# A change to a kernel

A Trainium2 kernel in raw Bass. Each change is traced through the code before it is run; then its result is given, and at the end why.

## The inputs

From the reference program:

~~~python
kernel_name = 'mk_decoder_postln_d1_seqx_r8_faa8b7'
~~~

The reference program's inputs, by name, type and shape:

~~~text
x: float32 [8, 256, 128]
ctx_1024: float32 [8, 256, 128]
L0_attn_ln_w: float32 [128]
L0_attn_ln_b: float32 [128]
L0_attn_W_in: float32 [128, 580]
L0_attn_dt_bias: float32 [4]
L0_attn_A_log: float32 [4]
L0_attn_D: float32 [4]
L0_attn_rms_w: float32 [256]
L0_attn_W_out: float32 [256, 128]
L0_xattn_Wq: float32 [128, 128]
L0_xattn_bq: float32 [128]
L0_xattn_Wk: float32 [128, 128]
L0_xattn_bk: float32 [128]
L0_xattn_Wv: float32 [128, 128]
L0_xattn_bv: float32 [128]
L0_xattn_Wo: float32 [128, 128]
L0_xattn_bo: float32 [128]
L0_ffn_gate_kernel: float32 [128, 8]
L0_ffn_w0: float32 [8, 128, 512]
L0_ffn_w1: float32 [8, 128, 512]
L0_ffn_wo: float32 [8, 512, 128]
~~~

## The kernel

This version passes the check below. Parts that the changes do not touch are left out, as marked.

~~~python
from contextlib import ExitStack
import itertools
import numpy as np
import concourse.bass as bass
from concourse import mybir
F32 = mybir.dt.float32
F32R = mybir.dt.float32r
I32 = mybir.dt.int32
U32 = mybir.dt.uint32
BF16 = mybir.dt.bfloat16
ACT = mybir.ActivationFunctionType
ALU = mybir.AluOpType
AX_X = mybir.AxisListType.X
P = 128
B = 8
S = 256
D = 128
NT = B * S // P
TPS = S // P
DI = 256
NS = 32
NH = 4
HP = DI // NH
ROPE = NS // 2
DZ = 2 * DI + 2 * NS
DIN = DZ + NH
AH = 16
HD = D // AH
# ... lines 29 to 33 left out
NPAIR = PAIRS_B * B
LEAD = 13
NE = 8
FF = 512
FC = FF // P
BANK = 512
TOPK = 2
# ... lines 41 to 49 left out
ROW, ROW_CODE, ROW_WEIGHT = D + 2, D, D + 1
EXPERT_ROWS = T + P
SLOT_ROWS = P + NE * EXPERT_ROWS
W_HEAD, W_REST = 0, 2 * FF
# ... lines 54 to 58 left out
SCALE = 1.0 / float(np.sqrt(np.float32(HD)))
LEADS_IN = 33
FIRST_TILES, FIRST_PACE, PACE = 7, 3, 4
GROUP = 4
TURNED_SUMS = 2
END_TILES, END_BY_ACT = (0, 2, 6, 10, 14, 16), 12
END_LAST = len(END_TILES) - 2
# ... lines 66 to 71 stand in the diff
COLUMN_HALVES = (slice(0, P // 2), slice(P // 2, P))
def columns(*widths):
# ... lines 74 to 76 left out
(W_K, W_V, B_Q, B_K, B_V), N_KV = columns(D, D, 1, 1, D)
# ... lines 78 to 83 left out
        self.engine, self.reached = engine, {}
    def wait_ge(self, sem, value):
        if self.reached.get(id(sem), 0) < value:
            self.engine.wait_ge(sem, value)
            self.reached[id(sem)] = value
class Own:
    def __init__(self, queue, sem):
        self.queue, self.sem, self.n = queue, sem, 0
# ... lines 92 to 96 left out
class Bank:
    def __init__(self, queue):
        self.queue, self.sem, self.value = queue, None, 0
    def freed_at(self, sem, value):
        self.sem, self.value = sem, value
# ... lines 102 to 167 left out
def front_order():
    yield "norm_inputs", 0
    for i in range(NT + 1):
        if i < NT:
# ... lines 172 to 181 stand in the diff
    yield "softplus",
    for g in range(NT // GROUP):
# ... lines 184 to 189 left out
def expert_halves():
    for i in range(SLOT_TILES + DOWN_LAG):
        first, second = [], []
# ... lines 193 to 217 left out
def middle_order():
    piece = whole_pieces = 0
    for n in range(FIRST_STEP, NPAIR):
        quad, odd = divmod(n, 2)
        exps = n if 0 <= n < NPAIR else None
# ... lines 223 to 229 left out
        for stage, lag in (("split_maxima", SPLIT_LAG), ("maxima_out", ROWS_LAG)):
            b, late = divmod(n + LEAD + 1 - lag, PAIRS_B)
            if not late and 1 <= b <= B:
                yield stage, b - 1
        yield from (stage for stage in after_attention(n) if stage[0] in READY)
        weighed = quad - 1
        if 0 <= weighed < NPAIR // 2:
            yield "weigh", weighed, odd
            if odd and weighed % GR == GR // 2 - 1:
# ... lines 239 to 244 stand in the diff
        elif n >= LAST_MIXER + 6 and piece + whole_pieces < PIECES + NE:
            if (n - LAST_MIXER) % 3 == 2:
                yield "load_down", whole_pieces
                whole_pieces += 1
            else:
                yield "split_weights", piece
                if W_RING <= piece + 2 < PIECES:
# ... lines 252 to 258 stand in the diff
        if n in UNREAD_IN_MIX:
            yield "unread_in_mix", UNREAD_IN_MIX[n]
# ... lines 261 to 268 left out
SUMS_MM, CS_T = 1, 2
USED, SELECTED, ADDRESSED = 6, 7, 8
# ... lines 271 to 277 stand in the diff
    "r2 ln2_var ln2_in ln2 x2 x2_t x2T rows_x2 gate_mm logit ge topped chosen rank_mm counted w_hi w_lo "
    "xg_t xT_hi xT_lo up_mm sil hid turn_mm hsT down_mm y_add "
    "end_var end_in end_scaled end_ln out_act out_dve"
).split()
ARRIVALS = (
    "rows0 rows1 rows2 rows3 ctx_g0 ctx_g1 w_first w_kv w_rest init_dram cs_out cs0 cs1 cs2 cs3 kw0 kw1 kr0 kr1 kr2 kr3 qw0 qw1 "
# ... lines 284 to 286 left out
def build(nc, A, out):
    ctx = ExitStack()
    with ctx:
# ... lines 290 to 292 left out
        def bank(n, k=1):
            return psum[:, n, :] if k == 1 else psum[:, n:n + k, :].rearrange("p k n -> p (k n)")
        s = {name: ctx.enter_context(nc.semaphore(f"s_{name}")) for name in SIGNALS}
        a = {name: ctx.enter_context(nc.semaphore(f"a_{name}")) for name in ARRIVALS}
        TE, V, C, G = nc.tensor, nc.vector, nc.scalar, nc.gpsimd
        EXPS, MAXIMA, AV, MISC, Y_SUMS, MIX = bank(0, 2), bank(2, 2), bank(4), bank(5), bank(6), bank(7)
        first, kv, rest = sb("first", [P, N_FIRST]), sb("kv", [P, N_KV]), sb("rest", [P, N_REST])
        ident, w_in, dt_bias = first[:, IDENT], first[:, W_IN], first[:, DT_BIAS]
        wk, wv, bv = kv[:, W_K], kv[:, W_V], kv[:, B_V]
        causal, after, before = rest[:, CAUSAL], rest[:, BELOW], rest[:, ABOVE]
# ... lines 303 to 305 left out
        ctx_in = sb("ctx_in", [P, NT, D])
        stats = sb("stats", [P, NT, 6])
        mv = sb("mv", [P, NT, 2])
        rstd = sb("rstd", [P, NT])
# ... lines 310 to 315 left out
        probs_all = sb("probs_all", [P, 4, 2, TPS, S])
        vals = sb("vals", [P, NT, AH, HD + 1])
        cT = sb("cT", [P, 2, S])
# ... lines 319 to 338 left out
        rows = sb("rows", [P, 2, TOPK, TPS, ROW])
# ... lines 340 to 360 left out
        hT = msb("hT", [P, 2, P])
        proj = msb("proj", [P, NT, DZ])
        dts = msb("dts", [P, NT, NH])
# ... lines 364 to 370 left out
        rot = msb("rot", [P, 2, NT, NS])
        split_qk = msb("split_qk", [P, 2, 2, S], F32R)
# ... lines 373 to 377 left out
        scores = msb("scores", [P, NT, P])
        xdt = msb("xdt", [P, 4, NH, HP])
# ... lines 380 to 402 left out
        xn = x1
# ... lines 404 to 410 stand in the diff
        oT = r2_oT[:, S:2 * S]
        r2 = r2_oT[:, 0:S].rearrange("p (k d) -> p k d", k=TPS)
        w_raw = work.rearrange("p (r n) -> p r n", n=FF)
# ... lines 414 to 419 left out
        sil = work[:, 0:2 * FF].rearrange("p (n c) -> p n c", n=2)
        hid = work[:, 2 * FF:4 * FF].rearrange("p (n c) -> p n c", n=2)
        all_up = w_split[:, :, :].rearrange("p e n -> p (e n)")
        all_down = w_down[:, :, :].rearrange("p e n -> p (e n)")
        y_back = [x1[:, :, :],
# ... lines 425 to 430 stand in the diff
            return ap.rearrange("b (t p) d -> p (b t) d", p=P)
# ... lines 432 to 436 left out
        W_FIRST, W_KV, W_REST_N = 16, 16, 16 * 2
# ... lines 438 to 462 left out
        def end_rows(g):
            return a["ctx_g0" if g == END_LAST else f"rows{g}"]
# ... lines 465 to 467 left out
        def sync_program():
            q, SY = Queue(nc.sync), nc.sync
            def load_tiles(dst, name, t0, n, sem):
# ... lines 471 to 480 stand in the diff
            for i, dram in enumerate((q_dram, k_dram)):
                SY.dma_start(dram.rearrange("b p c q -> p c b q")[:, 3],
                             zo[:, i, :].unsqueeze(1).to_broadcast([P, B, S])).then_inc(a["init_dram"], 16)
            q.wait_ge(s["consts_g"], ZEROS_SET)
# ... lines 485 to 500 stand in the diff
                r = b % RING
                q.wait_ge(a[f"kw{b % 2}"], 32 * (b // 2 + 1))
# ... lines 503 to 515 left out
            def maxima_out(b):
# ... lines 517 to 523 left out
            def load_sums(t):
# ... lines 525 to 527 left out
                q.wait_ge(s["decay"], t - 3)
# ... lines 529 to 559 left out
            stages = dict(keys_values=keys_values, query=query, load_keys=load_keys, load_queries=load_queries,
                          maxima_out=maxima_out, load_weights=load_weights, load_down=load_down, sums=sums, load_sums=load_sums,
# ... lines 562 to 574 left out
        def tensor_program():
            q = Queue(nc.tensor)
            misc, mix_bank = Bank(q), Bank(q)
            misc.freed_at(s["fall"], TURNED_SUMS)
            def turn_normed(t):
                slot = t % 2
                q.wait_ge(a["w_first"], W_FIRST)
                q.wait_ge(s["xn"], t + 1)
                q.wait_ge(s["hT"], t - 1)
                TE.transpose(bank(slot)[:, 0:P], xn[:, t, :], ident).then_inc(s["xn_t"], 1)
            def project(t):
                slot = t % 2
                pb = bank(2 + 2 * slot, 2)
                q.wait_ge(s["hT"], t + 1)
                q.wait_ge(s["proj"], t - 1)
                q.wait_ge(s["dts"], t - 1)
                TE.matmul(pb[:, 0:BANK], hT[:, slot, :], w_in[:, 0:BANK], start=True, stop=True)
# ... lines 592 to 609 stand in the diff
                q.wait_ge(s["rot"], GROUP // TPS * (g + 1))
                q.wait_ge(s["proj"], NT)
                q.wait_ge(s["dts"], NT)
                for i in range(2):
                    m = TE.transpose(bank(g)[:, i * P:(i + 1) * P],
                                     rot[:, i, GROUP * g:GROUP * (g + 1), :].rearrange("p t n -> p (t n)"), ident)
                m.then_inc(s["bc_t"], 1)
            def unread(k, n=S):
                q.wait_ge(s["proj"], NT)
                q.wait_ge(s["dts"], NT)
                for _ in range(k):
# ... lines 621 to 628 stand in the diff
                unread(1, P)
                q.wait_ge(s["steps_a"], CS_SET)
                TE.transpose(bank(6)[:, P:P + NT * NH], cs_rows[:, :], ident[0:NT * NH, 0:NT * NH]).then_inc(s["steps_pe"], 1)
                unread(1, P)
                q.wait_ge(s["steps_a"], CS_SET + 2)
                for t in range(TURNED_SUMS):
                    for h in range(NH):
                        m = TE.transpose(sums_turned(t)[:, h * P:(h + 1) * P], cs[:, t, h:h + 1].to_broadcast([P, P]), ident)
                    m.then_inc(s["steps_pe"], 1)
# ... lines 638 to 645 stand in the diff
                    TE.matmul(MIX[:, 0:S], ident, kv[:, 0:S], start=True, stop=True)
                    return
                if n > ALL_MAXIMA:
                    q.wait_ge(s["nmax"], NPAIR)
                    TE.matmul(MAXIMA[:, BANK:BANK + S], ident, kv[:, 0:S], start=True, stop=True)
# ... lines 651 to 654 left out
            def unread_in_mix(width):
                mix_bank.wait()
                TE.matmul(MIX[:, 0:width], ident, kv[:, 0:width], start=True, stop=True)
            def score_tiles():
                q.wait_ge(s["bcT"], NT // GROUP)
# ... lines 660 to 664 left out
            def mix_matrix(t):
                b, k = divmod(t, TPS)
                if k == 0:
# ... lines 668 to 670 left out
                    mix_bank.wait()
                    TE.matmul(MIX[at, 0:DI], rot[:, 0, t, :], xdec[:, b % 2].rearrange("p h c -> p (h c)"),
                              start=True, stop=True, tile_position=(0, at.start)).then_inc(s["state_mm"], 1)
# ... lines 674 to 680 stand in the diff
                    at, g = in_group(t)
                    q.wait_ge(s["state"], b + 1)
                    TE.matmul(Y_SUMS[:, DI:2 * DI], bcT[at, g, 1, :], state[at, :], start=True, stop=True,
                              tile_position=(at.start, 0)).then_inc(s["off_mm"], 1)
                q.wait_ge(s["mat"], t + 1)
# ... lines 686 to 692 stand in the diff
                bb = b % 2
                q.wait_ge(s["y_gated"], TPS * b + 2)
                q.wait_ge(s["yT"], b)
                mix_bank.wait()
                for k in range(TPS):
                    for c in range(2):
                        m = TE.transpose(MIX[:, (2 * k + c) * P:(2 * k + c + 1) * P], y[:, bb, k, c * P:(c + 1) * P], ident)
                m.then_inc(s["yT_t"], 1)
                mix_bank.freed_at(s["yT"], b + 1)
            def mix_project(b):
                q.wait_ge(s["yT"], b + 1)
                q.wait_ge(s["consts_g"], W_OUT_SET)
                mix_bank.wait()
# ... lines 706 to 710 left out
            def turn_x1(b):
                q.wait_ge(s["x1"], TPS * b + 2)
                mix_bank.wait()
                for k in range(TPS):
                    m = TE.transpose(MIX[:, k * P:(k + 1) * P], x1[:, TPS * b + k, :], ident)
                m.then_inc(s["x1_t"], 1)
                mix_bank.freed_at(s["x1T"], b + 1)
            def query(b):
# ... lines 719 to 725 stand in the diff
                j = 2 * half + i
                rows_j = slice(32 * j, 32 * j + 32)
                return TE.matmul(maxima_of(n)[:, i * BANK + k * S:i * BANK + (k + 1) * S],
                                 queries[rows_j, ring, r, k * P:(k + 1) * P], keys[rows_j, ring, r, :],
                                 start=True, stop=True, tile_position=(32 * j, 0))
            def exponent(n, k, i):
                b, pr = divmod(n, PAIRS_B)
# ... lines 733 to 738 left out
            def scores(n, later):
                if later is not None:
# ... lines 741 to 743 left out
                    slots = 2 if later - LEAD > LAST_MIXER else 1
                    q.wait_ge(s["nmax"], later - slots + 1)
                    if second_slot(later):
                        q.wait_ge(s["y_sum"], NT)
                        mix_bank.wait()
                    q.wait_ge(s["score"], GROUP)
                if n is not None:
# ... lines 751 to 756 stand in the diff
                        if n is not None:
                            m = exponent(n, k, i)
# ... lines 759 to 764 left out
            def maxima_out(b):
# ... lines 766 to 851 left out
            def place_tiles(part):
# ... lines 853 to 858 left out
                TE.matmul(at[:, 1, :], rest[:, ROW_BASE], to_slots[:, tiles_of], start=True, stop=True).then_inc(s["steps_pe"], 1)
            def turn_x2(i):
# ... lines 861 to 864 left out
                TE.transpose(shared(i)[1], xg[:, i % XG, 0:D], ident).then_inc(s["xg_t"], 1)
# ... lines 866 to 894 left out
            def down(i):
# ... lines 896 to 900 left out
                for c in range(FC):
# ... lines 902 to 913 stand in the diff
                          turn_x2=turn_x2, expert_of=expert_of, up=up, turn_hidden=turn_hidden, down=down)
            for stage, *at in middle_order():
                if stage in middle:
                    middle[stage](*at)
        def vector_program():
            q = Queue(nc.vector)
            own = Own(q, s["own_v"])
            def norm_inputs(g):
                tt = range(4 * g, 4 * g + 4)
                q.wait_ge(a[f"rows{g}"], 16)
# ... lines 924 to 926 left out
                for t in tt:
                    V.bn_aggr(mv[:, t, :], stats[:, t, :]).then_inc(s["var"], 1)
                if g:
                    return
                q.wait_ge(s["rstd"], 1)
                for t in tt:
                    V.tensor_scalar(xn[:, t, :], x_in[:, t, :], mv[:, t, 0:1], rstd[:, t:t + 1],
                                    ALU.subtract, ALU.mult).then_inc(s["xn"], 1)
            def project(t):
                q.wait_ge(s["proj"], t + 1)
                q.wait_ge(a["w_first"], W_FIRST)
                pb = bank(2 + 2 * (t % 2), 2)
# ... lines 939 to 952 stand in the diff
                cos, sin = (rope_cs[:, i, :].rearrange("p (t m n) -> p m t n", t=TPS, m=2) for i in range(2))
                q.wait_ge(s["proj"], TPS * b + 2)
                q.wait_ge(a["w_rest"], W_REST_N)
                q.wait_ge(s["rot"], b)
                for e in range(2):
                    own.step(V.tensor_tensor(rsc[:, :, :, e::2], bc[:, :, tt, 1 - e:ROPE:2], sin[:, :, :, e::2], ALU.mult))
                own.step(V.tensor_tensor(rot[:, :, tt, 0:ROPE], bc[:, :, tt, 0:ROPE], cos, ALU.mult))
                own.step(V.tensor_copy(rot[:, :, tt, ROPE:NS], bc[:, :, tt, ROPE:NS]))
                own.settle()
                V.tensor_tensor(rot[:, :, tt, 0:ROPE], rot[:, :, tt, 0:ROPE], rsc[:, :, :, :], ALU.add).then_inc(s["rot"], 1)
            def softplus():
                q.wait_ge(s["dts"], NT)
# ... lines 965 to 980 left out
                V.scalar_tensor_tensor(dts_flat, dts_flat, 0.0, sp_l[:, :], ALU.max, ALU.add).then_inc(s["steps_v"], 1)
# ... lines 982 to 985 left out
            def score_tiles():
                q.wait_ge(s["score_mm"], 1)
                for j in range(GROUP):
                    V.tensor_tensor(scores[:, j::GROUP, :], bank(j).rearrange("p (g l) -> p g l", l=P),
                                    causal.unsqueeze(1).to_broadcast([P, NT // GROUP, P]), ALU.mult).then_inc(s["score"], 1)
            def mix_matrix(t):
                if t == TURNED_SUMS:
                    q.wait_ge(s["fall"], TURNED_SUMS)
# ... lines 994 to 1000 stand in the diff
                bb, ring = b % 2, t % 4
                add = skip[:, ring].rearrange("p h c -> p (h c)")
                q.wait_ge(s["y_mm"], t + 1)
                if k == 1:
# ... lines 1005 to 1013 left out
                    add = yoff[:, :]
# ... lines 1015 to 1017 left out
                V.tensor_tensor(y[:, bb, k, :], Y_SUMS[:, 0:DI], add, ALU.add).then_inc(s["y_sum"], 1)
            def mix_residual(b):
# ... lines 1020 to 1023 left out
                for k in range(TPS):
                    V.scalar_tensor_tensor(r1[:, bb, k, :], MIX[:, k * D:(k + 1) * D], rms[:, bb, k:k + 1],
                                           x_in[:, TPS * b + k, :], ALU.mult, ALU.add).then_inc(s["r1"], 1)
# ... lines 1027 to 1032 left out
            def mix_norm(b):
                bb = b % 2
                q.wait_ge(s["ln1"], b + 1)
                for k in range(TPS):
                    V.tensor_scalar(x1[:, TPS * b + k, :], r1[:, bb, k, :], mv1[:, bb, k, 0:1], rs1[:, bb, k:k + 1],
# ... lines 1038 to 1044 stand in the diff
                b, pr = divmod(n, PAIRS_B)
                r, half = divmod(pr, 2)
# ... lines 1047 to 1051 left out
            def evacuate(b, half):
                if half:
# ... lines 1054 to 1056 left out
                    V.tensor_copy(avT[:, BANK:], AV).then_inc(s["av_hi"], 1)
# ... lines 1058 to 1067 left out
            def out_project(b):
# ... lines 1069 to 1071 left out
                V.tensor_tensor(r2, MISC[:, 0:S].rearrange("p (k d) -> p k d", k=TPS), x1[:, TPS * b:TPS * b + TPS, :],
                                ALU.add).then_inc(s["r2"], 1)
# ... lines 1074 to 1079 left out
            def x2_norm(b):
                q.wait_ge(s["ln2"], b + 1)
                q.wait_ge(s["r1"], TPS * (b + 1))
                for k in range(TPS):
                    V.tensor_scalar(x2[:, TPS * b + k, :], r2[:, k, :], mv2[:, k, 0:1], rs2[:, k:k + 1],
                                    ALU.subtract, ALU.mult).then_inc(s["x2"], 1)
# ... lines 1086 to 1151 left out
            def rank_tiles(part):
# ... lines 1153 to 1158 left out
                V.scalar_tensor_tensor(to_slots[:, tiles_of], iota[:, 0:n], slot_tile[:, :],
                                       tile_counts(part)[1].to_broadcast([P, n]), ALU.is_equal, ALU.mult).then_inc(s["steps_v"], 1)
# ... lines 1161 to 1171 left out
            def turn_x2(i):
                q.wait_ge(s["xT_hi"], i + 1)
                q.wait_ge(s["up_mm"], i - XT + 1)
                V.tensor_tensor(xT[:, i % XT, 1, :], shared(i)[1],
                                xT[:, i % XT, 0, :].bitcast(F32), ALU.subtract).then_inc(s["xT_lo"], 1)
# ... lines 1177 to 1179 left out
            def down(i):
                q.wait_ge(s["down_mm"], i + 1)
                q.wait_ge(a[f"g{i % XG}"], 16 * (i // XG + 1))
                q.wait_ge(a[f"y_out{i % Y_RING}"], 16 * (i // Y_RING))
# ... lines 1184 to 1195 stand in the diff
                          rank_tiles=rank_tiles, place_tiles=place_tiles,
                          up=up, turn_x2=turn_x2, down=down)
            for stage, *at in middle_order():
                if stage in middle:
                    middle[stage](*at)
            for g, tt in end_groups():
# ... lines 1202 to 1210 left out
                V.tensor_scalar(rs_u[:, tt], mv[:, tt, 1], 1.0, 4 * 1e-5, ALU.mult, ALU.add).then_inc(s["end_var"], 1)
                if g < END_LAST:
                    V.tensor_scalar(end_mean[:, tt], mv[:, tt, 0], -1.0, None, ALU.mult).then_inc(s["end_in"], 1)
            for t in range(END_BY_ACT, NT):
# ... lines 1215 to 1218 left out
                V.tensor_scalar(x2[:, t, :], x2[:, t, :], mv[:, t, 0:1], rstd[:, t:t + 1],
                                ALU.subtract, ALU.mult).then_inc(s["out_dve"], 1)
        def scalar_program():
            q = Queue(nc.scalar)
            C.dma_start(first[:, :], A["first"]).then_inc(a["w_first"], 16)
            C.dma_start(kv[:, :], A["kv"]).then_inc(a["w_kv"], 16)
            C.preload_act_table_set("silu_and_others")
            def turn_normed(t):
                slot = t % 2
                q.wait_ge(s["xn_t"], t + 1)
                q.wait_ge(a["w_first"], W_FIRST)
                q.wait_ge(s["proj_mm"], t - 1)
                C.activation(hT[:, slot, :], bank(slot)[:, 0:P], ACT.Identity,
                             bias=first[:, LN_B], scale=first[:, LN_W]).then_inc(s["hT"], 1)
            def project(t):
                q.wait_ge(s["proj_mm"], t + 1)
                C.activation(proj[:, t, :], bank(2 + 2 * (t % 2), 2)[:, 0:DZ], ACT.Silu).then_inc(s["proj"], 1)
# ... lines 1236 to 1248 stand in the diff
                q.wait_ge(s["steps_v"], ONE_SET)
                C.activation(sp_e[:, :], sp_d[:, :], ACT.Exp).then_inc(s["steps_a"], 1)
                q.wait_ge(s["steps_a"], SP_EXP)
                C.activation(sp_l[:, :], sp_e[:, :], ACT.Ln, bias=one[:, :]).then_inc(s["steps_a"], 1)
                q.wait_ge(a["w_rest"], W_REST_N)
                C.activation(neg_a[:, :], neg_a[:, :], ACT.Exp).then_inc(s["steps_a"], 1)
            def turn_bc(g):
                q.wait_ge(s["bc_t"], g + 1)
                C.activation(bcT[:, g].rearrange("p i l -> p (i l)"), bank(g)[:, 0:2 * P], ACT.Identity).then_inc(s["bcT"], 1)
            def sums():
                q.wait_ge(s["steps_pe"], SUMS_MM)
                C.activation(cs_rows[:, :], bank(6)[0:NT * NH, 0:P], ACT.Identity).then_inc(s["steps_a"], 1)
                C.activation(dec[:, :, :].rearrange("p t h -> p (t h)"), bank(7)[:, 0:NT * NH], ACT.Exp).then_inc(s["steps_a"], 1)
                q.wait_ge(s["steps_pe"], CS_T)
                turned = bank(6)[:, P:P + NT * NH]
                C.activation(cs[:, :, :].rearrange("p t h -> p (t h)"), turned, ACT.Identity).then_inc(s["steps_a"], 1)
                C.activation(ecs[:, :, :].rearrange("p t h -> p (t h)"), turned, ACT.Exp).then_inc(s["steps_a"], 1)
            def mix_exps(t):
                wide = cs_wide[:, t % 4].rearrange("p h l -> p (h l)")
                if t < TURNED_SUMS:
                    q.wait_ge(s["steps_pe"], CS_T + t + 1)
                    for h in range(NH):
                        fall = C.activation(cs_wide[:, t, h, :], sums_turned(t)[:, h * P:(h + 1) * P], ACT.Relu,
                                            scale=-1.0, bias=cs[:, t, h:h + 1])
                    fall.then_inc(s["fall"], 1)
                else:
                    q.wait_ge(s["diff"], t + 1 - TURNED_SUMS)
# ... lines 1276 to 1282 stand in the diff
                if k == 0:
                    at, _ = in_group(t + 1)
                    q.wait_ge(s["state_mm"], b + 1)
                    q.wait_ge(s["off_mm"], b)
                    C.activation(state[at, :], MIX[at, 0:DI], ACT.Identity).then_inc(s["state"], 1)
            def mix_square(t):
                b, k = divmod(t, TPS)
# ... lines 1290 to 1292 left out
                C.activation(ysq[:, :], y[:, b % 2, k, :], ACT.Square, accum_out=ss[:, b % 2, k:k + 1]).then_inc(s["sq"], 1)
            def turn_mixed(b):
                q.wait_ge(s["yT_t"], b + 1)
                q.wait_ge(s["out_mm"], b)
                C.activation(yT[:, :, :, :].rearrange("p k c l -> p (k c l)"), MIX, ACT.Identity).then_inc(s["yT"], 1)
            def turn_x1(b):
                q.wait_ge(s["x1_t"], b + 1)
                q.wait_ge(s["q_mm"], b)
                C.activation(x1T[:, :], MIX[:, 0:S], ACT.Identity).then_inc(s["x1T"], 1)
# ... lines 1302 to 1309 stand in the diff
                q.wait_ge(s["nm_t"], b + 1)
                if b:
                    q.wait_ge(a[f"mr{(b - 1) % RING}"], MAX_ROWS * ((b - 1) // RING + 1))
                C.activation(nm_rows[:, :], MISC[0:2 * AH, 0:S], ACT.Identity).then_inc(s["nm_out"], 1)
# ... lines 1314 to 1319 stand in the diff
                if half == 0:
                    q.wait_ge(s["av_mm"], GR * b + GR // 2)
                    q.wait_ge(s["heads_t"], TPS * b)
                    q.wait_ge(a["init_dram"], INIT)
                    C.activation(avT[:, 0:BANK], AV, ACT.Identity).then_inc(s["av_lo"], 1)
            def turn_heads(b):
                q.wait_ge(s["o_t"], b + 1)
                q.wait_ge(s["wo_mm"], b)
                C.activation(oT, MISC[:, 0:S], ACT.Identity).then_inc(s["oT"], 1)
            def split_x2(b):
                q.wait_ge(s["x2_t"], b + 1)
                q.wait_ge(s["gate_mm"], b)
                C.activation(x2T[:, :], MISC[:, 0:S], ACT.Identity).then_inc(s["x2T"], 1)
                q.wait_ge(s["x2"], TPS * (b + 1))
                q.wait_ge(a[f"slots{b % 2}"], 16 * TOPK * TPS * (b // 2))
                C.activation(rows[:, b % 2, :, :, 0:D], x2[:, TPS * b:TPS * b + TPS, :].unsqueeze(1).to_broadcast([P, TOPK, TPS, D]),
                             ACT.Identity).then_inc(s["rows_x2"], 1)
            def split_weights(n):
                e, i = divmod(n, 2)
                q.wait_ge(a[f"e{n % W_RING}"], 16 * (n // W_RING + 1))
                C.activation(w_split[:, e, W_HEAD + i * FF:W_HEAD + (i + 1) * FF], w_raw[:, n % W_RING, :],
                             ACT.Identity).then_inc(s["w_hi"], 1)
            def silu_table():
                C.preload_act_table_set("silu_and_others")
            def turn_x2(i):
                q.wait_ge(s["xg_t"], i + 1)
                q.wait_ge(s["up_mm"], i - XT + 1)
                C.activation(xT[:, i % XT, 0, :], shared(i)[1], ACT.Identity).then_inc(s["xT_hi"], 1)
            def up(i):
# ... lines 1349 to 1351 left out
                C.activation(sil[:, slot, :], up_bank(i, 0), ACT.Silu).then_inc(s["sil"], 1)
            def turn_hidden(i):
                slot = i % 2
# ... lines 1355 to 1366 stand in the diff
                if stage in middle:
                    middle[stage](*at)
            all_scattered(q)
            for g, tt in end_groups():
                C.dma_start(y_back[1][:, tt, :], y_rows(1)[:, tt, :]).then_inc(end_rows(g), 16)
            for g, tt in end_groups():
# ... lines 1373 to 1375 left out
                for t in range(tt.start, min(tt.stop, END_BY_ACT)):
                    C.activation(x2[:, t, :], x2[:, t, :], ACT.Identity, scale=rstd[:, t:t + 1],
                                 bias=end_mean[:, t:t + 1]).then_inc(s["out_act"], 1)
        def pool_program():
            q = Queue(nc.gpsimd)
            own = Own(q, s["own_g"])
            def norm_inputs(g):
                tt = slice(4 * g, 4 * g + 4)
                q.wait_ge(s["var"], 4 * (g + 1))
# ... lines 1385 to 1387 left out
                G.tensor_tensor(rstd[:, tt], rs_u[:, tt], minus_half[:, 0:4], ALU.pow).then_inc(s["rstd"], 1)
                if g == 0:
                    return
                q.wait_ge(s["rstd"], g + 1)
                for t in range(4 * g, 4 * g + 4):
                    G.tensor_scalar(xn[:, t, :], x_in[:, t, :], mv[:, t, 0:1], rstd[:, t:t + 1],
                                    ALU.subtract, ALU.mult).then_inc(s["xn"], 1)
            def mask_decays(t):
                if t < TURNED_SUMS:
                    return
                wide = cs_wide[:, t % 4]
                q.wait_ge(a[f"cs{t % 4}"], 16 * len(range(t % 4, t + 1, 4)) - 16 * (t % 4 < TURNED_SUMS))
                q.wait_ge(s["steps_a"], DEC_SET)
                G.tensor_tensor(wide, wide, cs[:, t, :].unsqueeze(2).to_broadcast([P, NH, P]), ALU.subtract).then_inc(s["diff"], 1)
            def scale_inputs(t):
# ... lines 1403 to 1406 left out
                q.wait_ge(s["y_mm"], t - 3)
                q.wait_ge(s["xdec"], (t - 4) // TPS + 1)
                G.tensor_tensor(xdt[:, r], xs, dts[:, t, :].unsqueeze(2).to_broadcast([P, NH, HP]), ALU.mult).then_inc(s["xdt"], 1)
                q.wait_ge(s["y_sum"], t - 3)
                G.tensor_tensor(skip[:, r], xs, d_skip[:, :].unsqueeze(2).to_broadcast([P, NH, HP]), ALU.mult).then_inc(s["skip"], 1)
                if k == 0:
                    q.wait_ge(s["xdt"], t + 1)
# ... lines 1414 to 1417 left out
            def mix(t):
# ... lines 1419 to 1421 left out
            def turn_mixed(b):
# ... lines 1423 to 1428 left out
            def mix_residual(b):
# ... lines 1430 to 1469 left out
            def split_weights(n):
                e, i = divmod(n, 2)
                head, rest = (w_split[:, e, c + i * FF:c + (i + 1) * FF] for c in (W_HEAD, W_REST))
# ... lines 1473 to 1495 left out
            middle = dict(mask_decays=mask_decays, scale_inputs=scale_inputs, mix=mix, turn_mixed=turn_mixed,
                          mix_residual=mix_residual, out_project=out_project, split_maxima=split_maxima, choose=choose, place_chosen=place_chosen,
# ... lines 1498 to 1521 left out
    slot = np.arange(SLOT_TILES)[None, :]
# ... lines 1523 to 1564 left out
~~~

## The check

Each version is built for the chip and then run in the instruction-level simulator with its race detector on. The run must end, and the outputs must be finite and agree with the reference within bounds. A version can fail by a data race, a semaphore race, a deadlock, NaN or inf, wrong values, a read of memory that it has not written, or a refusal by the build. The simulator fills memory that was never written with NaN and refuses most reads of bytes that still belong to an earlier tile.

## Change 1, to the kernel above

~~~diff
--- before.py
+++ after.py
@@ -66,6 +66,8 @@
 LAGS = (('load_queries', 12), ('query', 11), ('turn_x1', 10), ('mix_norm', 9), ('mix_residual', 7), ('mix_project', 7), ('turn_mixed', 6))
 TILE_LAGS = (('mix_square', 5), ('mix', 3), ('mix_matrix', 0), ('mix_exps', -1), ('scale_inputs', -5), ('mask_decays', -3), ('load_sums', -10))
 ALL_MAXIMA = NPAIR - LEAD
+KEYS_FROM = -LEADS_IN
+EARLY_TILES = 7
 FIRST_STEP, UNREAD_FROM = -LEADS_IN - 10, -LEADS_IN
 SPLIT_LAG, ROWS_LAG = 0, 3
 UNREAD_IN_MIX = {1: S, 4: S, 5: P, 8: 3 * P, 9: S, 13: 3 * P, 16: 3 * P, 17: 3 * P, 21: S, 24: 3 * P}
@@ -172,10 +174,7 @@
             yield "turn_normed", i
         if i >= 1:
             yield "project", i - 1
-        if i % 2 == 1:
-            yield "turn_context", i // 2
-        elif i >= 2:
-            yield "keys_values", i // 2 - 1
+        if i >= 2 and i % 2 == 0:
             yield "rotate", i // 2 - 1
         if i in (0, 2, 4):
             yield "norm_inputs", i // 2 + 1
@@ -239,6 +238,9 @@
                 yield "evacuate", weighed // GR, 0
         yield from (stage for stage in after_attention(n) if stage[0] not in READY)
         yield from mixer_step(n)
+        b, second = divmod(n - KEYS_FROM, 2)
+        if 0 <= b < B:
+            yield ("keys_values" if second else "turn_context"), b
         if n == LAST_MIXER + 4:
             for i in range(W_RING):
                 yield "load_weights", i
@@ -252,7 +254,9 @@
                     yield "load_weights", piece + 2
                 piece += 1
         yield from tiles_step(n)
-        if UNREAD_FROM <= n < 4 and n != 2 or n >= ALL_MAXIMA - 1:
+        if 0 <= b < B and second:
+            pass
+        elif UNREAD_FROM <= n < 4 and n != 2 or n >= ALL_MAXIMA - 1:
             yield "unread_step", n
         elif n % PAIRS_B == GR - 1:
             yield "unread_step", n
@@ -271,7 +275,7 @@
 RANKED, ADDRESSES = 5, 6
 SIGNALS = (
     "consts_g steps_pe steps_v steps_a own_v "
-    "var own_g rstd xn xn_t hT proj_mm proj dts rot ctx_t cT kv_mm split_hi split_lo valsb "
+    "var own_g rstd xn xn_t hT proj_mm proj dts rot ctx_t cT kv_mm key_hi key_lo split_hi split_lo valsb "
     "bc_t bcT score_mm score diff fall xdt skip xdec decay mat state_mm state off_mm "
     "y_mm y_sum y_gated sq yT_t yT rms_in rms out_mm r1 ln1_var ln1_in ln1 x1 x1_t x1T "
     "q_mm max_mm nmax nm_split nm_t nm_out exp_mm probs av_mm av_lo av_hi heads_t o_norm o_t oT wo_mm "
@@ -404,7 +408,9 @@
         bc = proj[:, :, 2 * DI:DZ].rearrange("p t (m n) -> p m t n", m=2)
         dts_flat = dts[:, :, :].rearrange("p t h -> p (t h)")
         work = ctx_in[:, :, :].rearrange("p t d -> p (t d)")
-        decay = work[:, 0:3 * NH * P].rearrange("p (r h l) -> p r h l", r=3, h=NH)
+        early = probs_all[:, :, :, :, :].rearrange("p n j k q -> p (n j k q)")
+        decays = [flat[:, 0:3 * NH * P].rearrange("p (r h l) -> p r h l", r=3, h=NH) for flat in (early, work)]
+        split_k = early[:, 3 * NH * P:3 * NH * P + 4 * S].bitcast(F32R).rearrange("p (n i q) -> p n i q", n=2, i=2)
         yT = w_in[:, 0:TPS * 2 * P].rearrange("p (k c l) -> p k c l", k=TPS, c=2)
         x2T = cT[:, 1, :]
         x2 = x_in
@@ -425,6 +431,8 @@
                   vals[:, :, :, :].rearrange("p t h d -> p (t h d)")[:, 0:NT * D].rearrange("p (t d) -> p t d", d=D)]
         def probs(n):
             return probs_all[:, n % 4]
+        def decay_of(t):
+            return decays[t >= EARLY_TILES][:, t % 3]
         def in_group(t):
             return slice(32 * (t % GROUP), 32 * (t % GROUP) + NS), t // GROUP
         def tiles(ap):
@@ -471,10 +479,10 @@
                 SY.dma_start(dst[:, t0:t0 + n, :], tiles(A[name])[:, t0:t0 + n, :]).then_inc(sem, 16)
             load_tiles(x_in, "x", 0, 4, a["rows0"])
             load_tiles(x_in, "x", 4, 4, a["rows1"])
-            load_tiles(ctx_in, "ctx_1024", 0, 8, a["ctx_g0"])
             SY.dma_start(mix_params[:, :], A["mix"]).then_inc(a["w_rest"], 16)
             load_tiles(x_in, "x", 8, 4, a["rows2"])
             load_tiles(x_in, "x", 12, 4, a["rows3"])
+            load_tiles(ctx_in, "ctx_1024", 0, 8, a["ctx_g0"])
             load_tiles(ctx_in, "ctx_1024", 8, 8, a["ctx_g1"])
             SY.dma_start(rest[:, :], A["rest"]).then_inc(a["w_rest"], 16)
             q.wait_ge(s["consts_g"], ZO_SET)
@@ -485,16 +493,16 @@
             SY.dma_start(slots_dram[0:P, :], zeros[:, :]).then_inc(a["init_dram"], 16)
             def keys_values(b):
                 slot = b % 2
-                head, rest = (split_qk[:, slot, i, :].bitcast(F32) for i in range(2))
-                q.wait_ge(s["split_hi"], b + 1)
+                head, rest = (split_k[:, slot, i, :].bitcast(F32) for i in range(2))
+                q.wait_ge(s["key_hi"], b + 1)
                 SY.dma_start(k_dram[b, :, 0:3:2, :], head.unsqueeze(1).to_broadcast([P, 2, S])).then_inc(a[f"kw{slot}"], 16)
-                q.wait_ge(s["split_lo"], b + 1)
+                q.wait_ge(s["key_lo"], b + 1)
                 SY.dma_start(k_dram[b, :, 1, :], rest).then_inc(a[f"kw{slot}"], 16)
             def query(b):
                 slot = b % 2
                 head, rest = (split_qk[:, slot, i, :].bitcast(F32) for i in range(2))
-                q.wait_ge(s["split_hi"], B + b + 1)
-                q.wait_ge(s["split_lo"], B + b + 1)
+                q.wait_ge(s["split_hi"], b + 1)
+                q.wait_ge(s["split_lo"], b + 1)
                 SY.dma_start(q_dram[b, :, 0:2, :], head.unsqueeze(1).to_broadcast([P, 2, S])).then_inc(a[f"qw{slot}"], 16)
                 SY.dma_start(q_dram[b, :, 2, :], rest).then_inc(a[f"qw{slot}"], 16)
             def load_keys(b):
@@ -592,18 +600,19 @@
                 TE.matmul(pb[:, BANK:DIN], hT[:, slot, :], w_in[:, BANK:DIN], start=True, stop=True).then_inc(s["proj_mm"], 1)
             def turn_context(b):
                 q.wait_ge(a[f"ctx_g{b // 4}"], 16)
+                q.wait_ge(s["score"], GROUP)
                 q.wait_ge(s["valsb"], TPS * b)
                 for k in range(TPS):
-                    m = TE.transpose(bank(6)[:, k * P:(k + 1) * P], ctx_in[:, TPS * b + k, :], ident)
+                    m = TE.transpose(bank(0)[:, k * P:(k + 1) * P], ctx_in[:, TPS * b + k, :], ident)
                 m.then_inc(s["ctx_t"], 1)
             def keys_values(b):
                 slot = b % 2
                 q.wait_ge(s["cT"], b + 1)
                 q.wait_ge(a["w_kv"], W_KV)
-                q.wait_ge(s["split_lo"], b)
-                TE.matmul(bank(7)[:, 0:S], wk[:, :], cT[:, slot, :], start=True, stop=True).then_inc(s["kv_mm"], 1)
-                for k in range(TPS):
-                    m = TE.matmul(bank(6)[:, S + k * P:S + (k + 1) * P], cT[:, slot, k * P:(k + 1) * P], wv[:, :],
+                q.wait_ge(s["key_lo"], b)
+                TE.matmul(bank(1)[:, 0:S], wk[:, :], cT[:, slot, :], start=True, stop=True).then_inc(s["kv_mm"], 1)
+                for k in range(TPS):
+                    m = TE.matmul(bank(0)[:, S + k * P:S + (k + 1) * P], cT[:, slot, k * P:(k + 1) * P], wv[:, :],
                                   start=True, stop=True)
                 m.then_inc(s["kv_mm"], 1)
             def turn_bc(g):
@@ -621,8 +630,6 @@
                     TE.matmul(bank(5)[:, 0:n], ident, w_in[:, 0:n], start=True, stop=True)
             def sums():
                 q.wait_ge(s["steps_v"], A_READY)
-                q.wait_ge(s["valsb"], NT)
-                q.wait_ge(s["split_lo"], B)
                 a_flat = a_raw[:, :, :].rearrange("p t h -> p (t h)")
                 TE.matmul(bank(6)[0:NT * NH, 0:P], a_flat, causal, start=True, stop=True)
                 TE.matmul(bank(7)[:, 0:NT * NH], after, a_flat, start=True, stop=True).then_inc(s["steps_pe"], 1)
@@ -638,8 +645,10 @@
             def unread_step(n):
                 if n < 0:
                     q.wait_ge(s["score"], GROUP)
+                    if n >= -LEAD:
+                        q.wait_ge(s["valsb"], NT)
                     for _ in range(1 + (n >= -9)):
-                        TE.matmul(EXPS[:, 0:S], ident, kv[:, 0:S], start=True, stop=True)
+                        TE.matmul((EXPS if n >= -LEAD else MAXIMA[:, BANK:])[:, 0:S], ident, kv[:, 0:S], start=True, stop=True)
                     return
                 if n in (ALL_MAXIMA - 1, ALL_MAXIMA):
                     q.wait_ge(s["nmax"], NPAIR - 1)
@@ -674,7 +683,7 @@
                     mix_bank.freed_at(s["state"], b + 1)
             def mix(t):
                 b, k = divmod(t, TPS)
-                r, ring = t % 3, t % 4
+                ring = t % 4
                 q.wait_ge(s["y_sum"], t)
                 q.wait_ge(s["steps_a"], DEC_SET)
                 if k == 1:
@@ -686,7 +695,7 @@
                 q.wait_ge(s["xdt"], t + 1)
                 for h in range(NH):
                     for rows in COLUMN_HALVES:
-                        m = TE.matmul(Y_SUMS[rows, h * HP:(h + 1) * HP], decay[:, r, h, rows], xdt[:, ring, h, :],
+                        m = TE.matmul(Y_SUMS[rows, h * HP:(h + 1) * HP], decay_of(t)[:, h, rows], xdt[:, ring, h, :],
                                       start=True, stop=True, tile_position=(0, rows.start))
                 m.then_inc(s["y_mm"], 1)
             def turn_mixed(b):
@@ -719,7 +728,7 @@
                 mix_bank.wait()
                 q.wait_ge(s["x1T"], b + 1)
                 TE.matmul(MIX[:, S:2 * S], wq[:, :], x1T[:, :], start=True, stop=True).then_inc(s["q_mm"], 1)
-                mix_bank.freed_at(s["split_lo"], B + b + 1)
+                mix_bank.freed_at(s["split_lo"], b + 1)
             def maximum(n, k, i):
                 b, pr = divmod(n, PAIRS_B)
                 ring, (r, half) = b % RING, divmod(pr, 2)
@@ -751,6 +760,8 @@
                     b = n // PAIRS_B
                     q.wait_ge(a[f"mr{b % RING}"], MAX_ROWS * (b // RING + 1))
                     q.wait_ge(s["probs"], n)
+                    q.wait_ge(s["valsb"], NT)
+                    q.wait_ge(s["key_lo"], B)
                 for k in range(TPS):
                     for i in range(2):
                         last = k == TPS - 1 and i == 1
@@ -902,12 +913,12 @@
                     m = TE.matmul(yb, hsT[:, i % HS, c * P:(c + 1) * P], all_down[:, c * D:][:, bass.ds(expert_at[i], D)],
                                   start=c == 0, stop=c == FC - 1)
                 m.then_inc(s["down_mm"], 1)
-            front = dict(turn_normed=turn_normed, project=project, turn_context=turn_context, keys_values=keys_values,
+            front = dict(turn_normed=turn_normed, project=project,
                          turn_bc=turn_bc, sums=sums, score_tiles=score_tiles, unread=unread)
             for stage, *at in front_order():
                 if stage in front:
                     front[stage](*at)
-            middle = dict(unread_step=unread_step, unread_in_mix=unread_in_mix, mix_matrix=mix_matrix, mix=mix, turn_mixed=turn_mixed, mix_project=mix_project,
+            middle = dict(turn_context=turn_context, keys_values=keys_values, unread_step=unread_step, unread_in_mix=unread_in_mix, mix_matrix=mix_matrix, mix=mix, turn_mixed=turn_mixed, mix_project=mix_project,
                           turn_x1=turn_x1, query=query, scores=scores, maxima_out=maxima_out, weigh=weigh,
                           divide=divide, turn_heads=turn_heads, out_project=out_project, split_x2=split_x2,
                           gate_top=gate_top, rank_chosen=rank_chosen, rank_tiles=rank_tiles, place_tiles=place_tiles,
@@ -939,14 +950,14 @@
                 V.tensor_tensor(dts[:, t, :], pb[:, DZ:DIN], dt_bias[:, :], ALU.add).then_inc(s["dts"], 1)
             def keys_values(b):
                 slot = b % 2
-                q.wait_ge(s["split_hi"], b + 1)
-                V.scalar_tensor_tensor(split_qk[:, slot, 1, :], bank(7)[:, 0:S], kv[:, B_K],
-                                       split_qk[:, slot, 0, :].bitcast(F32), ALU.add, ALU.subtract).then_inc(s["split_lo"], 1)
+                q.wait_ge(s["key_hi"], b + 1)
+                V.scalar_tensor_tensor(split_k[:, slot, 1, :], bank(1)[:, 0:S], kv[:, B_K],
+                                       split_k[:, slot, 0, :].bitcast(F32), ALU.add, ALU.subtract).then_inc(s["key_lo"], 1)
                 q.wait_ge(s["kv_mm"], 2 * b + 2)
                 q.wait_ge(s["consts_g"], VALS_ONES)
                 for k in range(TPS):
                     V.tensor_tensor(
-                        vals[:, TPS * b + k, :, 0:HD], bank(6)[:, S + k * P:S + (k + 1) * P].rearrange("p (h d) -> p h d", d=HD),
+                        vals[:, TPS * b + k, :, 0:HD], bank(0)[:, S + k * P:S + (k + 1) * P].rearrange("p (h d) -> p h d", d=HD),
                         bv[:, :].rearrange("p (h d) -> p h d", d=HD), ALU.add).then_inc(s["valsb"], 1)
             def rotate(b):
                 tt = slice(TPS * b, TPS * b + TPS)
@@ -994,7 +1005,7 @@
                     V.memset(AV, 0.0).then_inc(s["steps_v"], 1)
                 q.wait_ge(s["score"], GROUP)
                 q.wait_ge(s["decay"], t + 1)
-                V.tensor_tensor(decay[:, t % 3], decay[:, t % 3], scores[:, t, :].unsqueeze(1).to_broadcast([P, NH, P]),
+                V.tensor_tensor(decay_of(t), decay_of(t), scores[:, t, :].unsqueeze(1).to_broadcast([P, NH, P]),
                                 ALU.mult).then_inc(s["mat"], 1)
             def mix(t):
                 b, k = divmod(t, TPS)
@@ -1038,7 +1049,7 @@
                                     ALU.subtract, ALU.mult).then_inc(s["x1"], 1)
             def query(b):
                 slot = b % 2
-                q.wait_ge(s["split_hi"], B + b + 1)
+                q.wait_ge(s["split_hi"], b + 1)
                 V.scalar_tensor_tensor(split_qk[:, slot, 1, :], MIX[:, S:2 * S], kv[:, B_Q],
                                        split_qk[:, slot, 0, :].bitcast(F32), ALU.add, ALU.subtract).then_inc(s["split_lo"], 1)
             def maxima(n):
@@ -1184,12 +1195,12 @@
                 V.scalar_tensor_tensor(y_slot[:, i % Y_RING, :], shared(i)[0], xg[:, i % XG, ROW_WEIGHT:ROW], xg[:, i % XG, 0:D],
                                        ALU.mult, ALU.add).then_inc(s["y_add"], 1)
             V.memset(one[:, :], 1.0).then_inc(s["steps_v"], 1)
-            front = dict(project=project, keys_values=keys_values, rotate=rotate, norm_inputs=norm_inputs, softplus=softplus,
+            front = dict(project=project, rotate=rotate, norm_inputs=norm_inputs, softplus=softplus,
                          score_tiles=score_tiles)
             for stage, *at in front_order():
                 if stage in front:
                     front[stage](*at)
-            middle = dict(mix_matrix=mix_matrix, mix=mix, mix_residual=mix_residual, mix_norm=mix_norm,
+            middle = dict(keys_values=keys_values, mix_matrix=mix_matrix, mix=mix, mix_residual=mix_residual, mix_norm=mix_norm,
                           query=query, maxima=maxima, evacuate=evacuate,
                           divide=divide, out_project=out_project, x2_norm=x2_norm, gate_top=gate_top, choose=choose,
                           rank_chosen=rank_chosen, count_tiles=count_tiles,
@@ -1236,13 +1247,13 @@
             def turn_context(b):
                 q.wait_ge(s["ctx_t"], b + 1)
                 q.wait_ge(s["kv_mm"], 2 * (b - 1))
-                C.activation(cT[:, b % 2, :], bank(6)[:, 0:S], ACT.Identity).then_inc(s["cT"], 1)
+                C.activation(cT[:, b % 2, :], bank(0)[:, 0:S], ACT.Identity).then_inc(s["cT"], 1)
             def keys_values(b):
                 slot = b % 2
                 q.wait_ge(s["kv_mm"], 2 * b + 1)
                 q.wait_ge(a["w_kv"], W_KV)
                 q.wait_ge(a[f"kw{slot}"], 32 * (b // 2))
-                C.activation(split_qk[:, slot, 0, :], bank(7)[:, 0:S], ACT.Identity, bias=kv[:, B_K]).then_inc(s["split_hi"], 1)
+                C.activation(split_k[:, slot, 0, :], bank(1)[:, 0:S], ACT.Identity, bias=kv[:, B_K]).then_inc(s["key_hi"], 1)
             def softplus():
                 C.preload_act_table_set("natural_log_exp_and_others")
                 q.wait_ge(s["steps_v"], SP_IN)
@@ -1276,7 +1287,9 @@
                     C.activation(wide, wide, ACT.Relu, scale=-1.0).then_inc(s["fall"], 1)
                 q.wait_ge(s["fall"], t + 1)
                 q.wait_ge(s["y_mm"], t - 2)
-                C.activation(decay[:, t % 3].rearrange("p h l -> p (h l)"), wide,
+                if t >= EARLY_TILES:
+                    q.wait_ge(s["ctx_t"], B)
+                C.activation(decay_of(t).rearrange("p h l -> p (h l)"), wide,
                              ACT.Exp, scale=-1.0).then_inc(s["decay"], 1)
             def mix_matrix(t):
                 b, k = divmod(t, TPS)
@@ -1302,8 +1315,6 @@
             def query(b):
                 slot = b % 2
                 q.wait_ge(s["q_mm"], b + 1)
-                if b < 2:
-                    q.wait_ge(a[f"kw{slot}"], 32 * B // 2)
                 q.wait_ge(a[f"qw{slot}"], 32 * (b // 2))
                 C.activation(split_qk[:, slot, 0, :], MIX[:, S:2 * S], ACT.Identity, bias=kv[:, B_Q]).then_inc(s["split_hi"], 1)
             def maxima_out(b):
@@ -1314,6 +1325,9 @@
             def exps(n):
                 q.wait_ge(s["exp_mm"], n + 1)
                 q.wait_ge(s["av_mm"], n // 2 - 1)
+                q.wait_ge(s["y_mm"], EARLY_TILES)
+                for r in range(2):
+                    q.wait_ge(a[f"kw{r}"], 32 * B // 2)
                 C.activation(probs(n).rearrange("p j k q -> p (j k q)"), EXPS, ACT.Exp,
                              scale=SCALE).then_inc(s["probs"], 1)
             def evacuate(b, half):
@@ -1355,12 +1369,12 @@
                 q.wait_ge(s["turn_mm"], i + 1)
                 q.wait_ge(s["down_mm"], i - HS + 1)
                 C.activation(hsT[:, i % HS, :], hidden_bank(i), ACT.Identity).then_inc(s["hsT"], 1)
-            front = dict(turn_normed=turn_normed, project=project, turn_context=turn_context, keys_values=keys_values,
+            front = dict(turn_normed=turn_normed, project=project,
                          softplus=softplus, turn_bc=turn_bc, sums=sums)
             for stage, *at in front_order():
                 if stage in front:
                     front[stage](*at)
-            middle = dict(mix_exps=mix_exps, mix_matrix=mix_matrix, mix_square=mix_square, turn_mixed=turn_mixed, turn_x1=turn_x1, query=query, maxima_out=maxima_out, exps=exps, evacuate=evacuate,
+            middle = dict(turn_context=turn_context, keys_values=keys_values, mix_exps=mix_exps, mix_matrix=mix_matrix, mix_square=mix_square, turn_mixed=turn_mixed, turn_x1=turn_x1, query=query, maxima_out=maxima_out, exps=exps, evacuate=evacuate,
                           turn_heads=turn_heads, split_x2=split_x2, split_weights=split_weights, silu_table=silu_table,
                           turn_x2=turn_x2, up=up, turn_hidden=turn_hidden)
             for stage, *at in middle_order():
~~~

### Trace

1. The diff in order.
   - Constants: `KEYS_FROM = -33`, `EARLY_TILES = 7`.
   - `front_order`: drops `turn_context` and `keys_values`, keeps `rotate`.
   - `middle_order`: yields the two stages from n = -33 and skips `unread_step` at the second of each pair.
   - `SIGNALS`: adds `key_hi`, `key_lo`.
   - Buffers: `early` (over `probs_all`), `decays`, `split_k`, `decay_of`.
   - Sync: `ctx_g0` load moved later; key stores read `split_k`; `query` counts restart at b + 1.
   - PE: context and values in bank 0, keys in bank 1; `sums` loses two waits; `unread_step` picks bank 3 or bank 0; `mix` uses `decay_of`; `scores` gains `valsb` and `key_lo` waits.
   - V: same renames, and the stage moves to the middle.
   - ACT: same renames; `mix_exps` gains a `ctx_t` wait; `query` loses the `kw` wait; `exps` gains `y_mm` and `kw` waits.

2. Schedule. `divmod(n + 33, 2)` gives turn_context(0) at n = -33, keys_values(0) at -32, turn_context(3) at -27, turn_context(7) at -19, keys_values(7) at -18. The loop starts at FIRST_STEP = -43, so all 16 stages are yielded. `b` is assigned on every pass after `mixer_step`, and no printed line rebinds it before the later test. At n = -34, b = -1 and the test is false.

3. Sizes of the overlay. `probs_all` has 4·2·2·256 = 4096 floats per partition. Early decay takes 3·4·128 = 1536, and split_k takes 1536 to 2560 (4·256). Both fit. `work` has 16·128 = 2048 floats and its three decay slots take 1536.

4. Can `exps` overwrite early decay or split_k while they are read? It waits `y_mm` at 7, so mix(0) to mix(6), the only readers of early decay, are done. It also waits `kw0` and `kw1` at 32·8//2 = 128, which is four batches per slot at 32 each, so all key stores have landed. V's writes to split_k precede those stores through `key_lo`. Closed.

5. Decay handover. t = 6 uses early slot 0; t = 7 uses work slot 1. `q.wait_ge(s["ctx_t"], B)` at t = 7 means all eight context transposes have read `ctx_in`. Reuse inside early, t = 3 over t = 0, waits `y_mm` at 1. At t = 10, slot 1 of work waits `y_mm` at 8, which covers mix(7). Closed by these waits.

6. Key slot reuse. Can batch 2 increments meet the batch 0 wait on `kw0`? ACT waits `kw0` at 32·(2//2) = 32 before writing batch 2 and raising `key_hi` to 3, and Sync's batch 2 stores wait for that. Only batch 0 can make the first 32. For b = 7, slot 1, the wait is 96. Query no longer shares this buffer, so its removed `kw` wait has nothing left to protect, and its counts match its own increments. The counts agree.

7. Banks 0 and 1. turn_context(0) waits `score` at 4, so V's last reads of banks 0 to 3 are over. keys_values(0) waits `cT` at 1 before writing bank 0 columns 256 to 511, so ACT's read of bank 0 is over. V reads the values after `kv_mm` 2; turn_context(1) waits `valsb` 2. Bank 1: ACT reads at `kv_mm` 1, V reads after `key_hi`, and PE's next write waits `key_lo`. Exponents wait `valsb` 16 and `key_lo` 8 before writing banks 0 and 1. No PE write meets a reader.

8. `unread_step` destination. For n < -13 it writes `MAXIMA[:, BANK:]`, bank 3, whose last engine reader in the front is V's score_tiles, covered by `score` at 4. From -13 it writes bank 0 and waits `valsb` 16, already due from keys_values(7) at -18. On PSUM alone this is safe.

9. `sums` lost `valsb` and `split_lo`. Banks 6 and 7 no longer hold key or value sums, so those waits protected nothing there. But every block moved out of the front carried waits too: the removed PE `keys_values` carried `q.wait_ge(a["w_kv"], W_KV)`, and the ACT one carried the same.

10. Who reads `kv` on PE, and after which wait? `kv` is written by `C.dma_start(kv[:, :], A["kv"]).then_inc(a["w_kv"], 16)`. PE's `unread_step` for n < 0 does `TE.matmul(..., ident, kv[:, 0:S], ...)`, reading columns 0 to 255, real bytes of that load. Its only wait at n < -13 is `score` at GROUP. Formerly all eight keys_values ran on PE in the front and had passed `w_kv` before any middle step.

11. Order at n = -33: turn_context(0) is yielded; then `0 <= b < B and second` has b = 0, second = 0, false; then `UNREAD_FROM <= n < 4 and n != 2` is true, so unread_step(-33) is yielded. keys_values(0), the first PE stage with the `w_kv` wait, comes at n = -32. The read therefore precedes the wait in PE's own stream. If the remainder branch also hits an n below -33, that is earlier still.

12. Does `score` >= 4 carry `w_kv` indirectly? Its chain is V score_tiles, `score_mm`, `bcT`, `bc_t`, `rot`, `proj` and `dts`, resting on `w_first` and `w_rest`. turn_context(0) adds `ctx_g0` and `valsb` 0. In the printed ACT front (turn_normed, project, softplus, turn_bc, sums) no wait on `w_kv` remains. ACT issued the load, but issuing is not completion: the Trainium skill's DMA page says completion is not FIFO per issuing engine and that only the full semaphore count shows data landed. The `w_rest` loads are separate DMAs on Sync's queue, not ACT's, and prove nothing for `kv`. Some front lines are left out (PE 660 to 664, V 965 to 980, Pool), but none of the printed front stages uses `kv`.

13. The product of this matmul is never read, so its values cannot spoil an output. It is still a PE read of SBUF against a DMA write with no ordering edge, which a race detector judges without regard to use. V's read of `bv` and ACT's of `B_K` follow keys_values' own `w_kv` waits and are ordered.

14. Deadlock check. exps(0) needs `y_mm` 7; with FIRST_TILES = 7 at pace 3, tile 6 falls well before n = 0. mix_exps(7) needs turn_context(7) at -19, and the same pacing puts it later. load_keys positions are left out; with keys_values(0) at -32 and maxima from about -13 nothing printed points to a cycle.

15. Weighing: overlays, banks and counts close. The standing fault is unread_step(-33) reading `kv` one step before PE first waits for `w_kv`. It is present on every schedule as a missing order. The forecast is a data race on `kv`; the remaining doubt is a `w_kv` wait in a left-out front line.

Verdict before the run: it fails with a data race (chance of passing: 24 in 100).

### Result

The version failed with a data race.

~~~text
RaceCondition: Single-core race (core 0)
READ(kv) without proper synchronization with prior op WRITE(kv) that updates a_w_kv to 16, but this READ only waited on a_w_kv >= 0. The prior op is SDMA packets on HWDGE queue of Activation (qActDynamicHW) engines 0,1,2,3,4,5,6,7,8,9,10,11,12,13,14,15 (#1 on engine 0).
Prior Instruction I-7399 : ACT DMACopy out=[dt.float32@kv_set:[[386, 128], [1, 386]]] in=[dt.float32@in_kv_set:[[386, 128], [1, 386]]] queue=qActDynamicHW mode=Copy oob_is_err=True cce_op=AluOpType.bypass single_packet=False ant_dge_precooked=True  update:S[a_w_kv]+=16
Current Instruction I-1186 :  PE Matmult wait:S[s_score]>=4 out=[dt.float32@banks_set+1536:[[4096, 128], [1, 256]]] in=[dt.float32@kv_set:[[386, 128], [1, 256]], dt.float32@first_set:[[714, 128], [1, 128]]] start_tensor_calc=True stop_tensor_calc=True tile_size=(128, 128) tile_position=(0, 0) 
~~~

## Trying a fix

Steps 10 to 12 found this: the PE Matmult is unread_step's read of kv columns 0 to 255, into bank 3 (banks_set+1536). It waited only s_score>=4, and a_w_kv>=0 where the load's 16 was due. The wait belongs in that branch.

~~~diff
--- before.py
+++ after.py
@@ -646,4 +646,5 @@
                 if n < 0:
                     q.wait_ge(s["score"], GROUP)
+                    q.wait_ge(a["w_kv"], W_KV)
                     if n >= -LEAD:
                         q.wait_ge(s["valsb"], NT)
~~~

PE now waits for the full 16 of w_kv before its first read of kv, even if the remainder branch yields an unread_step below -33. The load waits for nothing in PE, so no cycle arises. Queue drops the repeated waits, and unread_in_mix comes later in PE's stream. The risk left is a second fault behind this one, in the moved decay slots or in left-out users of probs_all and the stage order. Chance of passing: 83 in 100.

The patched version passed the check.

The run confirms that the added wait orders the PE read after the load, and that no second fault sat behind it; the patched version was not run on a chip. The patch cures the fault for the check and keeps all of the change. It gives up the overlap of the first unread matmuls with a `kv` load still in flight. The printed lines show no other place to mend.

## Why change 1 failed

A read must be ordered after the DMA that wrote its bytes, for instance by the reader's own wait for the full count of that DMA's semaphore or through another engine's signal that follows such a wait. The flagged read had neither. The Trainium skill's DMA page agrees that only the full count shows landed data. In the passing kernel, PE's `keys_values` ran in the front, so its `q.wait_ge(a["w_kv"], W_KV)` preceded every middle step.

The product is unread, and `maximum` later overwrites bank 3 with `start=True`.

On a chip. Only the checker objects to this; by the code and the pages no harm to the result on a chip follows (not run).

The trace in hindsight. The forecast was right. Steps 10 to 12 decided it, and they hold.

Step 4 is false in "the only readers of early decay": V's `mix_matrix` also reads and rewrites `decay_of(t)`. The closure survives, since mix(6) follows that work and `y_mm` 7 covers it.

Step 15 singles out unread_step(-33). That read is uncovered, but the flagged matmul is likely an earlier step from `elif n % PAIRS_B == GR - 1`, which step 11 allowed for: `Queue.wait_ge` drops repeated waits, and `turn_context(0)` already waits `score` at n = -33.

Step 12's proviso on left-out lines is settled by the message. Step 14 leaned on unseen pacing and `load_keys` placement; the patched version's pass settles that deadlock doubt.

To carry over. When a stage moves later in an engine's stream, list the DMA semaphores it waited for, then check that every instruction now ahead of it that reads those buffers is still ordered after the loads, by its own wait or through another signal, including matmuls whose results are discarded.
